# A change to a kernel

A Trainium2 kernel in raw Bass. Each change is traced through the code before it is run; then its result is given, and at the end why.

## The inputs

From the reference program:

~~~python
kernel_name = 'mk_xattn_ffn_d1_seqx_r8_f67cd1'
~~~

The reference program's inputs, by name, type and shape:

~~~text
x: float32 [16, 128, 256]
ctx_2048: float32 [16, 128, 256]
L0_xattn_ln_w: float32 [256]
L0_xattn_ln_b: float32 [256]
L0_xattn_wq: float32 [2048, 256]
L0_xattn_wq_scale: float32 []
L0_xattn_q_in_scale: float32 [256]
L0_xattn_wqx: float32 [2048, 256]
L0_xattn_wqx_scale: float32 []
L0_xattn_qx_in_scale: float32 [256]
L0_xattn_wk: float32 [1024, 256]
L0_xattn_wk_scale: float32 []
L0_xattn_k_in_scale: float32 [256]
L0_xattn_wv: float32 [1024, 256]
L0_xattn_wv_scale: float32 []
L0_xattn_v_in_scale: float32 [256]
L0_xattn_w_kv_x: float32 [2048, 256]
L0_xattn_qln_w: float32 [128]
L0_xattn_qln_b: float32 [128]
L0_xattn_kln_w: float32 [128]
L0_xattn_kln_b: float32 [128]
L0_xattn_qxln_w: float32 [128]
L0_xattn_qxln_b: float32 [128]
L0_xattn_kxln_w: float32 [128]
L0_xattn_kxln_b: float32 [128]
L0_xattn_wproj: float32 [256, 4096]
L0_xattn_proj_w_scale: float32 []
L0_xattn_proj_in_scale: float32 []
L0_xattn_proj_smooth: float32 [4096]
L0_ffn_gate_w: float32 [8, 256]
L0_ffn_w1: float32 [8, 512, 256]
L0_ffn_w2: float32 [8, 256, 512]
L0_ffn_w3: float32 [8, 512, 256]
~~~

## The kernel

This version passes the check below. Parts that the changes do not touch are left out, as marked.

~~~python
import numpy as np
import concourse.bass as bass
from concourse import mybir
from collections import namedtuple
from contextlib import ExitStack
B, S, H = 16, 128, 256
D, NH, G = 128, 16, 8
E_, F_ = 8, 512
P = 128
KC = H // P
UH = 4
UG = UH * G // NH
HALF = NH // UH
NU = 2 * HALF
QW, KW = UH * D, UG * D
NL = UH + UG
LW = NL * D
CORE, CROSS = 0, 1
R_SUM, R_STAT, R_T, R_LOGIT, R_TOP, R_RANK, R_PLACE, R_SEND0, R_SEND1 = 6, 7, 0, 1, 2, 3, 4, 4, 6
U_XQX, U_XT = 1, 2
PEELED = 3
L_NORM, L_QKT, L_SCORE, L_PT, L_HEAD, L_QUANT, L_OUT = 1, 2, 3, 4, 5, 6, 7
FC = F_ // P
T_ALL = B * S
K_TOP = 2
REG = T_ALL + P
NT = K_TOP * T_ALL // P + E_ - 1
SPARE = E_ - 1
RW = H + 2
EPS = 1e-5
FP8_MAX = 448.0
FP8_TINY = 2.0 ** -6
SCORE = float(1.0 / np.sqrt(D))
WS = 16.0
C_LNW, C_LNB, C_IN, C_SMOOTH = 0, KC, 2 * KC, 2 * KC + 4 * KC
C_LN = C_SMOOTH + 2 * NH
C_S = C_LN + 8
C_E = C_S + 6
C_BASE = C_E + E_
C_TILE = C_BASE + E_
C_P = C_TILE + NT
C_DEST = C_P + 1
NCST = C_DEST + B * K_TOP
V_Q, V_K, V_V, V_QX = range(4)
def attention(nc: bass.Bass, m, x, ctxT, wunit, wpunit, wup, wdown, gateT, tri, pads, cst, eye):
    h_all, ident, c_sb, w_hi, w_lo, wp_hi, wp_lo, cntb = m.h_all, m.ident, m.c_sb, m.w_hi, m.w_lo, m.wp_hi, m.wp_lo, m.cntb
    fp32, f16, bf16, u16 = mybir.dt.float32, mybir.dt.float16, mybir.dt.bfloat16, mybir.dt.uint16
    u32, i32 = mybir.dt.uint32, mybir.dt.int32
    ALU, ACT, AX = mybir.AluOpType, mybir.ActivationFunctionType, mybir.AxisListType
    with ExitStack() as es:
        def sb(name, shape, dt=fp32):
            return es.enter_context(nc.sbuf_tensor(name, shape, dt))
        def ps(name, shape, dt=fp32):
            return es.enter_context(nc.psum_tensor(name, shape, dt))
        def sem(name):
            return es.enter_context(nc.semaphore(name))
        mark = sb("mark", [P, 1])
        pmark = sb("pmark", [P, K_TOP])
        rin = sb("rin", [P, 4 * KC])
        rsm = sb("rsm", [P, 2 * NH])
        ws = sb("ws", [P, 2, NL])
        epsw = sb("epsw", [P, 2, NL])
        neghalf = sb("neghalf", [P, NL])
        psc = sb("psc", [P, 1])
        w_raw = sb("w_raw", [P, 2, KC, QW + 2 * KW])
        wp_raw = sb("wp_raw", [P, 2, UH, H])
        w_sum = sb("w_sum", [P, 2, KC * NL])
        w_mean = sb("w_mean", [P, 2, KC * NL])
        xst = sb("xst", [P, 6])
        xmv = sb("xmv", [P, 2])
        xr = sb("xr", [P, 2])
        xc = sb("xc", [P, H])
        tT = sb("tT", [P, KC, P])
        xy = sb("xy", [P, 3 * KC, P])
        xyb = sb("xyb", [P, 3 * KC, P], bf16)
        xm = sb("xm", [P, 3 * KC, P], bf16)
        xs = sb("xs", [P, 3 * KC, P], bf16)
        xq = sb("xq", [P, 4, KC, P], bf16)
        ctx_raw = sb("ctx_raw", [P, KC, P])
        ctx_hi = sb("ctx_hi", [P, KC, P], f16)
# ... lines 81 to 107 left out
        hmv = sb("hmv", [P, 2])
        hr = sb("hr", [P, 2])
        row = sb("row", [P, RW])
        x2T = sb("x2T", [P, KC, P])
# ... lines 112 to 121 left out
        rank = sb("rank", [P, 2, E_])
        place = sb("place", [P, E_])
        placed = sb("placed", [P, K_TOP, E_])
        posf = sb("posf", [P, K_TOP])
# ... lines 126 to 137 left out
        names = ("half_ok c_in x0_in x_in w_in0 w_in1 ctx_in setup rsm_ok wscaled wsummed wmeaned wcentred w_hi_ok w_lo_ok wp_lo_ok "
                 "xstat xmean xvar xfac xc_ok xT_ok tT_ok xdiv xclip xmask xmagic xadd xq_core xq_cross "
                 "ctx_hi_ok ctx_ok proj copied squared summed var fac normed qkT_ps qkT_ok "
                     "scores maxed negmax exped inverted probs pT_ps pT_ok heads y_ok clipped masked magic added catq_ok "
                     "attn h_ok r_in h_st h_mv h_var h_fac x2_ok x2T_ps x2T_ok lg_ps lg_ok top_ok topi_ok topf_ok dl_ok ed_ok "
                 "den_ok p0_ok p1_ok chosen_ok member_ok rank_ps rank_ok place_ok count_ok placed_ok posf_ok pos_ok "
                 "tail_ok tail0 tail1 sent0 sent1 padf_ok padi_ok pads_in pads_sent spare_in "
# ... lines 145 to 147 left out
        def need(eng, sm, b, k):
            if isinstance(b, int):
                if NU * b + k > 0:
                    eng.wait_ge(sm, min(NU * b + k, NU * B))
            else:
                eng.wait_ge(sm, b * NU + k)
        def need_b(eng, sm, b, k=0, per=1):
            if isinstance(b, int):
                if per * (b + k) > 0:
                    eng.wait_ge(sm, per * (b + k))
            else:
                eng.wait_ge(sm, b * per + per * k)
        def live(b, k):
            return not isinstance(b, int) or 0 <= NU * b + k < B * NU
        def has(b):
            return not isinstance(b, int) or 0 <= b < B
        def batches(eng, slot):
            for b in range(PEELED):
                for u in range(NU):
                    slot(b, u)
            with eng.Fori(PEELED, B - 1) as b:
                for u in range(NU):
                    slot(b, u)
            for n in range(NU * (B - 1), NU * (B + 1) + R_SEND1 + 1):
                slot(n // NU, n % NU)
        block = es.enter_context(nc.Block())
# ... lines 174 to 191 left out
            def expert_up(e):
                sp.dma_start(w_raw[:, e % 2, :, :].rearrange("p c n -> p (c n)"), wup[e]).then_inc((s.xw_in0, s.xw_in1)[e % 2], 16)
            def expert_down(e):
                sp.dma_start(wp_raw[:, e % 2, :, :].rearrange("p c n -> p (c n)"), wdown[e]).then_inc((s.xp_in0, s.xp_in1)[e % 2], 16)
# ... lines 196 to 215 left out
        def _(pe):
            def input_transposed(bx):
                need_b(pe, s.xc_ok, bx, 1)
                for c in range(KC):
                    last = nc.tensor.transpose(ps_kT[:, KW + c * P:KW + (c + 1) * P], xc[:, c * P:(c + 1) * P], ident[:, :])
                last.then_inc(s.xT_ok, 1)
            def routing(b, u):
                if u == R_T and has(b - 2):
                    need(pe, s.qkT_ok, b, u - L_QKT)
                    need_b(pe, s.x2_ok, b, -1)
                    for c in range(KC):
                        last = nc.tensor.transpose(ps_kT[:, KW + c * P:KW + (c + 1) * P], row[:, c * P:(c + 1) * P], ident[:, :])
                    last.then_inc(s.x2T_ps, 1)
                if u == R_LOGIT and has(b - 2):
                    need_b(pe, s.x2T_ok, b, -1)
                    for c in range(KC):
                        last = nc.tensor.matmul(ps_kT[:, KW:KW + E_], x2T[:, c, :], gate[:, c, :], start=(c == 0), stop=(c == KC - 1))
                    last.then_inc(s.lg_ps, 1)
                if u == R_LOGIT + 1 and has(b - 2):
                    need_b(pe, s.lg_ok, b, -1)
                if u == R_RANK and has(b - 2):
                    need_b(pe, s.member_ok, b, -1)
                    nc.tensor.matmul(ps_kT[:, KW:KW + E_], upper[:, :], member[:, :], start=True, stop=True)
                    nc.tensor.matmul(ps_kT[:, KW + E_:KW + 2 * E_], ones[:, :], member[:, :], start=True, stop=True).then_inc(s.rank_ps, 1)
                if u == R_RANK + 1 and has(b - 2):
                    need_b(pe, s.rank_ok, b, -1)
            def slot(b, u):
                k = u - L_SCORE
                if live(b, k):
                    need(pe, s.qkT_ok, b, k + 1)
# ... lines 246 to 250 left out
                    last.then_inc(s.scores, 1)
                if live(b, u):
                    if isinstance(b, int) and b == 0:
                        pe.wait_ge(s.w_hi_ok, u + 1)
                        pe.wait_ge(s.w_lo_ok, u + 1)
                        pe.wait_ge(s.wp_lo_ok, u + 1)
                    if u == 0:
                        need_b(pe, s.xq_core, b, 1)
                    if u == HALF:
                        need_b(pe, s.xq_cross, b, 1)
                        need_b(pe, s.ctx_ok, b, 1)
                    need(pe, s.copied, b, u)
                    cross = u >= HALF
                    def project(dst, version, lo, w):
                        for c in range(KC):
                            for half, wt in enumerate((w_hi, w_lo)):
                                last = nc.tensor.matmul(dst, xq[:, version, c, :], wt[:, u, c, lo:lo + w],
                                                        start=(c == 0 and half == 0), stop=(c == KC - 1 and half == 1))
                        return last
                    last = project(ps_q[:, :], V_QX if cross else V_Q, 0, QW)
                    if not cross:
                        project(ps_kv[:, 0:KW], V_K, QW, KW)
                        last = project(ps_kv[:, KW:2 * KW], V_V, QW + KW, KW)
                    else:
                        for c in range(KC):
                            for i, (a, w) in enumerate(((ctx_hi, w_hi), (ctx_hi, w_lo), (ctx_lo, w_hi))):
                                last = nc.tensor.matmul(ps_kv[:, :], a[:, c, :], w[:, u, c, QW:QW + 2 * KW],
                                                        start=(c == 0 and i == 0), stop=(c == KC - 1 and i == 2))
                    last.then_inc(s.proj, 1)
                k = u - L_PT
                if live(b, k):
                    need(pe, s.probs, b, k + 1)
                    need(pe, s.pT_ok, b, k)
                    for j in range(UH):
                        last = nc.tensor.transpose(ps_pT[:, j * P:(j + 1) * P], pp[:, k % 2, j, :], ident[:, :])
                    last.then_inc(s.pT_ps, 1)
                k = u - L_QKT
                if live(b, k):
                    need(pe, s.normed, b, k + 1)
                    need(pe, s.qkT_ok, b, k)
                    if u == 2 and isinstance(b, int) and b == 0:
                        need_b(pe, s.tT_ok, 0, 1)
                    if u == U_XT + 1 and has(b + 1):
                        need_b(pe, s.tT_ok, b, 2)
                    routing(b, u)
                    if u == U_XT and has(b + 1):
                        input_transposed(b + 1)
                    for j in range(NL):
                        dst = ps_qT[:, j * P:(j + 1) * P] if j < UH else ps_kT[:, (j - UH) * P:(j - UH + 1) * P]
                        last = nc.tensor.transpose(dst, qn[:, k % 2, j * P:(j + 1) * P], ident[:, :])
                    last.then_inc(s.qkT_ps, 1)
                else:
                    routing(b, u)
                k = u - L_OUT
                if live(b, k):
                    uu = k % NU
                    need(pe, s.catq_ok, b, k + 1)
                    if uu == 0:
                        need_b(pe, s.h_ok, b, 0)
                    for j in range(UH):
                        for half, wt in enumerate((wp_hi, wp_lo)):
                            last = nc.tensor.matmul(ps_y[:, 0:H], catq[:, k % 2, j * P:(j + 1) * P], wt[:, uu, j, :],
                                                    start=(uu == 0 and j == 0 and half == 0),
                                                    stop=(uu == NU - 1 and j == UH - 1 and half == 1))
                    last.then_inc(s.attn, 1)
                k = u - L_HEAD
                if live(b, k):
                    need(pe, s.pT_ok, b, k + 1)
                    need(pe, s.copied, b, k + 1)
                    need(pe, s.y_ok, b, k)
                    per = UH // UG
                    for g in range(UG):
                        last = nc.tensor.matmul(ps_o[:, g * per * P:(g + 1) * per * P], vv[:, k % NU, g * D:(g + 1) * D],
                                                pT[:, k % 2, g * per:(g + 1) * per, :], start=True, stop=True)
                    last.then_inc(s.heads, 1)
            pe.wait_ge(s.c_in, 32)
            pe.wait_ge(s.r_in, 32)
            input_transposed(0)
            batches(pe, slot)
        @block.scalar
        def _(act):
            def col(i):
                return c_sb[:, i:i + 1]
            def input_evacuated(bx):
                need_b(act, s.xT_ok, bx, 1)
                need_b(act, s.xdiv, bx, 0, 2)
                for c in range(KC):
                    last = nc.scalar.activation(tT[:, c, :], ps_kT[:, KW + c * P:KW + (c + 1) * P], ACT.Identity,
                                                bias=col(C_LNB + c), scale=col(C_LNW + c))
                last.then_inc(s.tT_ok, 1)
            def high_parts(u):
                act.wait_ge(s.wcentred, u + 1)
                nc.scalar.activation(wp_hi[:, u, :, :], wp_raw[:, u % 2, :, :], ACT.Copy)
                nc.scalar.activation(w_hi[:, u, :, :], w_raw[:, u % 2, :, :], ACT.Copy).then_inc(s.w_hi_ok, 1)
            def expert_high_parts(n):
                e = n - NU * (B - 1) - 1
                if 0 <= e < E_:
                    act.wait_ge((s.xw_in0, s.xw_in1)[e % 2], 16 * (e // 2 + 1))
                    act.wait_ge(s.proj, NU * (B - 1) + e + 1)
                    nc.scalar.activation(w_hi[:, e, :, :], w_raw[:, e % 2, :, :], ACT.Copy, scale=WS).then_inc(s.xw_hi, 1)
                e -= L_OUT
                if 0 <= e < E_:
                    act.wait_ge((s.xp_in0, s.xp_in1)[e % 2], 16 * (e // 2 + 1))
                    act.wait_ge(s.attn, NU * (B - 1) + e + 1)
                    nc.scalar.activation(wp_hi[:, e, :, :], wp_raw[:, e % 2, :, :], ACT.Copy, scale=WS).then_inc(s.xp_hi, 1)
            def routing(b, u):
                if u == R_T and has(b - 2):
                    need_b(act, s.x2T_ps, b, -1)
                    nc.scalar.activation(x2T[:, :, :], ps_kT[:, KW:KW + KC * P].rearrange("p (c s) -> p c s", c=KC),
                                         ACT.Copy).then_inc(s.x2T_ok, 1)
                if u == R_LOGIT and has(b - 2):
                    need_b(act, s.lg_ps, b, -1)
                    nc.scalar.activation(lg[:, :], ps_kT[:, KW:KW + E_], ACT.Copy).then_inc(s.lg_ok, 1)
                if u == R_RANK and has(b - 2):
                    need_b(act, s.rank_ps, b, -1)
                    nc.scalar.activation(rank[:, :, :].rearrange("p a e -> p (a e)"), ps_kT[:, KW:KW + 2 * E_], ACT.Copy).then_inc(s.rank_ok, 1)
                    need_b(act, s.dl_ok, b, -1)
                    nc.scalar.activation(ed[:, :], dl[:, :], ACT.Exp).then_inc(s.ed_ok, 1)
                if u == R_SEND0 and has(b - 2):
                    need_b(act, s.tail_ok, b, -1)
                    nc.scalar.activation(row[:, H:RW], tail[:, 0, :], ACT.Copy).then_inc(s.tail0, 1)
                if u == R_SEND1 and has(b - 2):
                    need_b(act, s.sent0, b, -1, 16)
                    nc.scalar.activation(row[:, H:RW], tail[:, 1, :], ACT.Copy).then_inc(s.tail1, 1)
            def slot(b, u):
# ... lines 376 to 379 left out
                if u == 1 and live(b, 0):
                    need_b(act, s.ctx_in, b, 1, 16)
                    need(act, s.proj, b, 0)
                    nc.scalar.activation(ctx_hi[:, :, :], ctx_raw[:, :, :], ACT.Copy).then_inc(s.ctx_hi_ok, 1)
                k = u - L_SCORE
                if live(b, k):
                    need(act, s.negmax, b, k + 1)
# ... lines 387 to 392 left out
                if live(b, u):
# ... lines 394 to 399 left out
                    nc.scalar.activation(vv[:, u, :], ps_kv[:, KW:2 * KW], ACT.Copy).then_inc(s.copied, 1)
                k = u - L_PT
                if live(b, k):
                    need(act, s.pT_ps, b, k + 1)
                    need(act, s.heads, b, k - 1)
                    nc.scalar.activation(pT[:, k % 2, :, :], ps_pT[:, :], ACT.Copy).then_inc(s.pT_ok, 1)
                k = u - L_QKT
                if live(b, k):
                    o = C_LN + 4 * (1 if k % NU >= HALF else 0)
# ... lines 409 to 411 left out
                    nc.scalar.activation(qkT[:, k % 2, QW:LW], ps_kT[:, 0:KW], ACT.Identity, bias=col(o + 3),
                                         scale=col(o + 2)).then_inc(s.qkT_ok, 1)
                    if u == U_XT and has(b + 1):
                        input_evacuated(b + 1)
                routing(b, u)
                k = u - L_HEAD
                if live(b, k):
                    need(act, s.heads, b, k + 1)
# ... lines 420 to 431 left out
        def _(dve):
            def scaled(dst, src, col_, **kw):
                return nc.vector.tensor_scalar(dst, src, col_, None, ALU.mult, **kw)
            def col(i):
                return c_sb[:, i:i + 1]
# ... lines 437 to 454 left out
            def low_parts(u):
                dve.wait_ge(s.w_hi_ok, u + 1)
                nc.vector.tensor_tensor(w_lo[:, u, :, :], w_raw[:, u % 2, :, :], w_hi[:, u, :, :], ALU.subtract).then_inc(s.w_lo_ok, 1)
            def expert_low_parts(n):
                e = n - NU * (B - 1) - 1
                if 0 <= e < E_:
                    dve.wait_ge(s.xw_hi, e + 1)
                    nc.vector.scalar_tensor_tensor(out=w_lo[:, e, :, :], in0=w_raw[:, e % 2, :, :], scalar=WS, in1=w_hi[:, e, :, :],
                                                   op0=ALU.mult, op1=ALU.subtract).then_inc(s.xw_lo, 1)
                e -= L_OUT
                if 0 <= e < E_:
                    dve.wait_ge(s.xp_hi, e + 1)
                    nc.vector.scalar_tensor_tensor(out=wp_lo[:, e, :, :], in0=wp_raw[:, e % 2, :, :], scalar=WS, in1=wp_hi[:, e, :, :],
                                                   op0=ALU.mult, op1=ALU.subtract).then_inc(s.xp_lo, 1)
            def statistics(b):
                need_b(dve, s.h_ok, b, 0)
                nc.vector.memset(mark[:, :], 0.0)
                nc.vector.bn_stats(hst[:, :], h_all[:, b - 1, :]).then_inc(s.h_st, 1)
                need_b(dve, s.h_st, b, 0)
                nc.vector.memset(mark[:, :], 0.0)
                nc.vector.bn_aggr(hmv[:, :], hst[:, :]).then_inc(s.h_mv, 1)
                need_b(dve, s.h_mv, b, 0)
                nc.vector.tensor_scalar(hr[:, 0:1], hmv[:, 1:2], EPS, None, ALU.add).then_inc(s.h_var, 1)
            def choice(b):
                need_b(dve, s.lg_ok, b, -1)
                nc.vector.memset(mark[:, :], 0.0)
                nc.vector.max(top[:, :], lg[:, :]).then_inc(s.top_ok, 1)
                need_b(dve, s.top_ok, b, -1)
                need_b(dve, s.ed_ok, b, -2)
                nc.vector.tensor_tensor(dl[:, :], top[:, 1:2], top[:, 0:1], ALU.subtract).then_inc(s.dl_ok, 1)
                nc.vector.max_index(topi[:, :], top[:, :], lg[:, :]).then_inc(s.topi_ok, 1)
                need_b(dve, s.topi_ok, b, -1)
                nc.vector.tensor_copy(topf[:, :], topi[:, :]).then_inc(s.topf_ok, 1)
                need_b(dve, s.topf_ok, b, -1)
                shape = [P, K_TOP, E_]
                nc.vector.tensor_tensor(chosen[:, :, :], topf[:, 0:K_TOP].unsqueeze(2).to_broadcast(shape),
                                        c_sb[:, C_E:C_E + E_].unsqueeze(1).to_broadcast(shape), ALU.is_equal).then_inc(s.chosen_ok, 1)
                need_b(dve, s.chosen_ok, b, -1)
                nc.vector.tensor_tensor(member[:, :], chosen[:, 0, :], chosen[:, 1, :], ALU.add).then_inc(s.member_ok, 1)
            def placing(b):
                need_b(dve, s.rank_ok, b, -1)
                nc.vector.tensor_tensor(place[:, :], rank[:, 0, :], cntb[:, :], ALU.add).then_inc(s.place_ok, 1)
                need_b(dve, s.ed_ok, b, -1)
                nc.vector.tensor_scalar(den[:, :], ed[:, :], 1.0, WS, ALU.add, ALU.mult).then_inc(s.den_ok, 1)
# ... lines 499 to 502 left out
                shape = [P, K_TOP, E_]
                nc.vector.tensor_tensor(placed[:, :, :], chosen[:, :, :], place[:, :].unsqueeze(1).to_broadcast(shape),
                                        ALU.mult).then_inc(s.placed_ok, 1)
                need_b(dve, s.p0_ok, b, -1)
# ... lines 507 to 517 left out
            def input_statistics(bx):
                dve.wait_ge(s.x0_in if isinstance(bx, int) and bx == 0 else s.x_in, 16)
                nc.vector.bn_stats(xst[:, :], h_all[:, bx, :]).then_inc(s.xstat, 1)
                need_b(dve, s.xstat, bx, 1)
                nc.vector.memset(mark[:, :], 0.0)
                nc.vector.bn_aggr(xmv[:, :], xst[:, :]).then_inc(s.xmean, 1)
                need_b(dve, s.xmean, bx, 1)
                nc.vector.tensor_scalar(xr[:, 0:1], xmv[:, 1:2], 1.0 + EPS, EPS * EPS, ALU.mult, ALU.add).then_inc(s.xvar, 1)
            def input_normalised(bx):
                need_b(dve, s.xfac, bx, 1)
                need_b(dve, s.xT_ok, bx, 0)
                nc.vector.tensor_scalar(xc[:, :], h_all[:, bx, :], xmv[:, 0:1], xr[:, 1:2], ALU.subtract, ALU.mult).then_inc(s.xc_ok, 1)
            def input_quantised(bx, done, *steps):
                core = done is s.xq_core
                v, nv = (V_Q, 3) if core else (V_QX, 1)
                n = nv * KC
                def after(sm):
                    if isinstance(bx, int):
                        dve.wait_ge(sm, 2 * bx + (1 if core else 2))
                    else:
                        dve.wait_ge(sm, bx * 2 + (1 if core else 2))
                if 0 in steps:
                    need_b(dve, s.tT_ok, bx, 1)
                    scales = rin[:, v * KC:(v + nv) * KC].rearrange("p (v c) -> p v c", c=KC)
                    nc.vector.tensor_tensor(xy[:, 0:n, :].rearrange("p (v c) s -> p v c s", c=KC),
                                            tT[:, :, :].unsqueeze(1).to_broadcast([P, nv, KC, P]),
                                            scales.unsqueeze(3).to_broadcast([P, nv, KC, P]), ALU.mult).then_inc(s.xdiv, 1)
                if 1 in steps:
                    after(s.xdiv)
                    nc.vector.tensor_scalar(xyb[:, 0:n, :], xy[:, 0:n, :], FP8_MAX, -FP8_MAX, ALU.min, ALU.max).then_inc(s.xclip, 1)
                if 2 in steps:
                    after(s.xclip)
                    nc.vector.tensor_scalar(xm[:, 0:n, :].bitcast(u16), xyb[:, 0:n, :].bitcast(u16), 0x7F80, None,
                                            ALU.bitwise_and).then_inc(s.xmask, 1)
                if 3 in steps:
                    after(s.xmask)
                    nc.vector.tensor_scalar(xm[:, 0:n, :], xm[:, 0:n, :], FP8_TINY, 24.0, ALU.max, ALU.mult).then_inc(s.xmagic, 1)
                if 4 in steps:
                    after(s.xmagic)
                    nc.vector.tensor_tensor(xs[:, 0:n, :], xyb[:, 0:n, :], xm[:, 0:n, :], ALU.add).then_inc(s.xadd, 1)
                if 5 in steps:
                    after(s.xadd)
                    need(dve, s.proj, bx, HALF - NU if core else 0)
                    dst = (xq[:, 0:3, :, :] if core else xq[:, 3:4, :, :]).rearrange("p v c s -> p (v c) s")
                    nc.vector.tensor_tensor(dst, xs[:, 0:n, :], xm[:, 0:n, :], ALU.subtract).then_inc(done, 1)
            def inputs(b, u, place):
                if has(b):
                    if (u, place) == (0, 1):
                        input_quantised(b, s.xq_cross, 0)
                    if (u, place) == (0, 2):
                        input_quantised(b, s.xq_cross, 1)
                    if (u, place) == (1, 1):
                        input_quantised(b, s.xq_cross, 2)
                    if (u, place) == (2, 0):
                        input_quantised(b, s.xq_cross, 3)
                    if (u, place) == (2, 1):
                        input_quantised(b, s.xq_cross, 4)
                    if (u, place) == (2, 2):
                        input_quantised(b, s.xq_cross, 5)
                if has(b + 1):
                    if (u, place) == (U_XQX, 2):
                        input_statistics(b + 1)
                    if (u, place) == (U_XT, 0):
                        input_normalised(b + 1)
                    if (u, place) == (3, 1):
                        input_quantised(b + 1, s.xq_core, 0)
                    if (u, place) == (3, 2):
                        input_quantised(b + 1, s.xq_core, 1)
                    if (u, place) == (4, 1):
                        input_quantised(b + 1, s.xq_core, 2)
                    if (u, place) == (5, 1):
                        input_quantised(b + 1, s.xq_core, 3)
                    if (u, place) == (5, 2):
                        input_quantised(b + 1, s.xq_core, 4)
                    if (u, place) == (7, 1):
                        input_quantised(b + 1, s.xq_core, 5)
            def slot(b, u):
                if isinstance(b, int) and b == 0:
                    if u + 1 < NU:
                        low_parts(u + 1)
                    if u + 2 < NU:
                        weights(u + 2)
                if isinstance(b, int):
                    expert_low_parts(NU * b + u)
                k = u - L_QKT
                if live(b, k):
                    need(dve, s.fac, b, k + 1)
                    need(dve, s.qkT_ps, b, k - 1)
                    nc.vector.tensor_tensor(qn[:, k % 2, :].rearrange("p (h d) -> p h d", d=D),
                                            raw[:, k % 2, :].rearrange("p (h d) -> p h d", d=D),
                                            sfac[:, :].unsqueeze(2).to_broadcast([P, NL, D]), ALU.mult).then_inc(s.normed, 1)
                inputs(b, u, 0)
                ko, ks, kv = u - L_QUANT, u - L_SCORE, u - L_NORM
                kind = CROSS if kv % NU >= HALF else CORE
                if live(b, ks):
                    need(dve, s.scores, b, ks + 1)
                    nc.vector.tensor_reduce(smax[:, ks % 2, :], ps_s[:, :].rearrange("p (h t) -> p h t", t=P), AX.X,
                                            ALU.max).then_inc(s.maxed, 1)
                if live(b, ko):
                    need(dve, s.y_ok, b, ko + 1)
                    nc.vector.tensor_scalar(yb[:, :], y32[:, ko % 2, :, :].rearrange("p h t -> p (h t)"), FP8_MAX, -FP8_MAX,
                                            ALU.min, ALU.max).then_inc(s.clipped, 1)
                if live(b, ko):
                    need(dve, s.clipped, b, ko + 1)
                    nc.vector.tensor_scalar(ym[:, :].bitcast(u16), yb[:, :].bitcast(u16), 0x7F80, None,
                                            ALU.bitwise_and).then_inc(s.masked, 1)
                if live(b, ks):
                    need(dve, s.maxed, b, ks + 1)
                    need(dve, s.exped, b, ks - 1)
                    nc.vector.tensor_scalar(nmax[:, ks % 2, :], smax[:, ks % 2, :], -SCORE, None, ALU.mult).then_inc(s.negmax, 1)
                if live(b, ko):
                    need(dve, s.masked, b, ko + 1)
                    nc.vector.tensor_scalar(ym[:, :], ym[:, :], FP8_TINY, 24.0, ALU.max, ALU.mult).then_inc(s.magic, 1)
                if u == R_T and has(b - 2):
                    need_b(dve, s.h_fac, b, -1)
                    need_b(dve, s.sent1, b, -2, 16)
                    need_b(dve, s.x2T_ps, b, -2)
                    nc.vector.tensor_scalar(row[:, 0:H], h_all[:, b - 2, :], hmv[:, 0:1], hr[:, 1:2], ALU.subtract,
                                            ALU.mult).then_inc(s.x2_ok, 1)
                inputs(b, u, 1)
                if live(b, kv):
                    need(dve, s.squared, b, kv + 1)
                    nc.vector.tensor_reduce(ssum[:, :], sq[:, :].rearrange("p (h d) -> p h d", d=D), AX.X,
                                            ALU.add).then_inc(s.summed, 1)
                if live(b, ko):
                    need(dve, s.magic, b, ko + 1)
                    nc.vector.tensor_tensor(ya[:, :], yb[:, :], ym[:, :], ALU.add).then_inc(s.added, 1)
                if live(b, kv):
                    need(dve, s.summed, b, kv + 1)
                    need(dve, s.fac, b, kv)
                    nc.vector.scalar_tensor_tensor(out=svar[:, :], in0=ssum[:, :], scalar=1.0 / D, in1=epsw[:, kind, :],
                                                   op0=ALU.mult, op1=ALU.add).then_inc(s.var, 1)
                if live(b, ko):
                    need(dve, s.added, b, ko + 1)
                    need(dve, s.attn, b, ko - 1)
                    nc.vector.tensor_tensor(catq[:, ko % 2, :], ya[:, :], ym[:, :], ALU.subtract).then_inc(s.catq_ok, 1)
                if live(b, ks):
                    need(dve, s.exped, b, ks + 1)
                    need(dve, s.probs, b, ks - 1)
                    nc.vector.reciprocal(rinv[:, ks % 2, :], esum[:, ks % 2, :]).then_inc(s.inverted, 1)
                if u == R_SUM and has(b - 1):
                    need(dve, s.attn, b, 0)
                    h = h_all[:, b - 1, :]
                    nc.vector.scalar_tensor_tensor(out=h, in0=ps_y[:, 0:H], scalar=psc[:, :], in1=h,
                                                   op0=ALU.mult, op1=ALU.add).then_inc(s.h_ok, 1)
                if u == R_STAT and has(b - 1):
                    statistics(b)
                if u == R_TOP and has(b - 2):
                    choice(b)
                if u == R_PLACE and has(b - 2):
                    placing(b)
                inputs(b, u, 2)
            dve.wait_ge(s.c_in, 32)
            nc.vector.reciprocal(rsm[:, :], c_sb[:, C_SMOOTH:C_SMOOTH + 2 * NH])
            nc.vector.reciprocal(rin[:, :], c_sb[:, C_IN:C_IN + 4 * KC])
            nc.vector.tensor_tensor(psc[:, :], col(C_S + 4), col(C_S + 5), ALU.mult)
            nc.vector.memset(ws[:, CROSS, UH:NL], 1.0)
            for kind, lo, n, c in ((CORE, 0, UH, C_S), (CORE, UH, UG, C_S + 1), (CROSS, 0, UH, C_S + 3)):
                last = nc.vector.tensor_copy(ws[:, kind, lo:lo + n], col(c).to_broadcast([P, n]))
            last.then_inc(s.rsm_ok, 1)
            dve.wait_ge(s.rsm_ok, 1)
            nc.vector.tensor_scalar(rsm[:, 0:NH], rsm[:, 0:NH], col(C_S + 2), None, ALU.mult).then_inc(s.rsm_ok, 1)
            nc.vector.tensor_tensor(epsw[:, :, :], ws[:, :, :], ws[:, :, :], ALU.mult).then_inc(s.setup, 1)
            dve.wait_ge(s.setup, 1)
            nc.vector.reciprocal(epsw[:, :, :], epsw[:, :, :]).then_inc(s.setup, 1)
            dve.wait_ge(s.setup, 2)
            nc.vector.tensor_scalar(epsw[:, :, :], epsw[:, :, :], EPS, None, ALU.mult).then_inc(s.setup, 1)
            dve.wait_ge(s.setup, 3)
            nc.vector.tensor_copy(cntb[:, :], c_sb[:, C_BASE:C_BASE + E_]).then_inc(s.setup, 1)
            nc.vector.memset(ones[:, :], 1.0)
            input_statistics(0)
            weights(0)
            input_normalised(0)
            weights(1)
            input_quantised(0, s.xq_core, 0, 1, 2, 3, 4, 5)
            low_parts(0)
            dve.wait_ge(s.r_in, 32)
            nc.vector.tensor_copy(upper[:, :], upper32[:, :])
            batches(dve, slot)
            dve.wait_ge(s.count_ok, B)
            nc.vector.tensor_scalar(padf[:, :], cntb[:, :], col(C_P), None, ALU.add).then_inc(s.padf_ok, 1)
            dve.wait_ge(s.padf_ok, 1)
            nc.vector.tensor_copy(padi[:, :], padf[:, :]).then_inc(s.padi_ok, 1)
        @block.gpsimd
        def _(pool):
            def input_factor(bx):
                need_b(pool, s.xvar, bx, 1)
                nc.gpsimd.tensor_tensor(xr[:, 1:2], xr[:, 0:1], neghalf[:, 0:1], ALU.pow).then_inc(s.xfac, 1)
            def send(k, done):
                nc.gpsimd.tensor_tensor(pmark[:, k:k + 1], neghalf[:, 0:1], neghalf[:, 0:1], ALU.mult)
                nc.gpsimd.indirect_dma_start(out=m.rows[:, :], out_offset=bass.IndirectOffsetOnAxis(ap=posi[:, k:k + 1], axis=0),
                                             in_=row[:, :], in_offset=None).then_inc(done, 16)
            def centred(u):
                pool.wait_ge(s.wmeaned, u + 1)
                for c in range(KC):
                    v = w_raw[:, u % 2, c, 0:LW].rearrange("p (h d) -> p h d", d=D)
                    m = w_mean[:, u % 2, c * NL:(c + 1) * NL].unsqueeze(2).to_broadcast([P, NL, D])
                    last = nc.gpsimd.tensor_tensor(v, v, m, ALU.subtract)
                last.then_inc(s.wcentred, 1)
            def low_parts(u):
                pool.wait_ge(s.w_hi_ok, u + 1)
                nc.gpsimd.tensor_tensor(wp_lo[:, u, :, :], wp_raw[:, u % 2, :, :], wp_hi[:, u, :, :], ALU.subtract).then_inc(s.wp_lo_ok, 1)
            def slot(b, u):
                if isinstance(b, int) and b == 0:
                    if u + 1 < NU:
                        low_parts(u + 1)
                    if u + 2 < NU:
                        centred(u + 2)
                k = u - L_NORM
                if live(b, k):
                    need(pool, s.var, b, k + 1)
                    need(pool, s.normed, b, k)
                    nc.gpsimd.tensor_tensor(sfac[:, :], svar[:, :], neghalf[:, :], ALU.pow).then_inc(s.fac, 1)
                if u == 1 and live(b, 0):
                    need_b(pool, s.ctx_hi_ok, b, 1)
                    nc.gpsimd.tensor_tensor(ctx_lo[:, :, :], ctx_raw[:, :, :], ctx_hi[:, :, :], ALU.subtract).then_inc(s.ctx_ok, 1)
                k = u - L_SCORE
                if live(b, k):
                    need(pool, s.inverted, b, k + 1)
                    need(pool, s.exped, b, k + 1)
                    nc.gpsimd.tensor_tensor(pp[:, k % 2, :, :], pp[:, k % 2, :, :],
                                            rinv[:, k % 2, :].unsqueeze(2).to_broadcast([P, UH, P]),
                                            ALU.mult).then_inc(s.probs, 1)
                if live(b, u):
                    need(pool, s.copied, b, u + 1)
                    need(pool, s.summed, b, u)
                    nc.gpsimd.tensor_tensor(sq[:, :], raw[:, u % 2, :], raw[:, u % 2, :], ALU.mult).then_inc(s.squared, 1)
                if u == U_XQX and has(b + 1):
                    input_factor(b + 1)
                if u == R_STAT and has(b - 1):
                    need_b(pool, s.h_var, b, 0)
                    nc.gpsimd.tensor_tensor(hr[:, 1:2], hr[:, 0:1], neghalf[:, 0:1], ALU.pow).then_inc(s.h_fac, 1)
                if u == R_SEND0 and has(b - 2):
                    need_b(pool, s.tail0, b, -1)
                    need_b(pool, s.pos_ok, b, -1)
                    send(0, s.sent0)
                if u == R_SEND1 and has(b - 2):
                    need_b(pool, s.tail1, b, -1)
                    send(1, s.sent1)
            nc.gpsimd.memset(neghalf[:, :], -0.5).then_inc(s.half_ok, 1)
            pool.wait_ge(s.half_ok, 1)
            input_factor(0)
            centred(0)
            centred(1)
            low_parts(0)
            batches(pool, slot)
            pool.wait_ge(s.padi_ok, 1)
            pool.wait_ge(s.pads_in, 16)
            pool.wait_ge(s.sent0, 16 * B)
            pool.wait_ge(s.sent1, 16 * B)
            for e in range(E_):
                nc.gpsimd.indirect_dma_start(out=m.rows[:, :], out_offset=bass.IndirectOffsetOnAxis(ap=padi[:, e:e + 1], axis=0),
                                             in_=padrow[:, e, :], in_offset=None).then_inc(s.pads_sent, 16)
            pool.wait_ge(s.pads_sent, 16 * E_)
def experts(nc: bass.Bass, m, out):
    fp32, f16, i32 = mybir.dt.float32, mybir.dt.float16, mybir.dt.int32
    ALU, ACT, AX = mybir.AluOpType, mybir.ActivationFunctionType, mybir.AxisListType
    R = 4
    L_UP, L_HT, L_DOWN = 1, 2, 3
    LAST = NT + L_DOWN
    ROUNDS = NT // R
    with ExitStack() as es:
        def sb(name, shape, dt=fp32):
            return es.enter_context(nc.sbuf_tensor(name, shape, dt))
        def ps(name, shape, dt=fp32):
            return es.enter_context(nc.psum_tensor(name, shape, dt))
        cnt = sb("t_cnt", [P, E_])
        half = sb("t_half", [P, E_])
        tiles = sb("t_tiles", [P, E_])
        scan = [sb(f"t_scan{i}", [P, E_]) for i in range(3)]
        skip = sb("t_skip", [P, E_])
        past = sb("t_past", [P, NT, E_])
        jump = sb("t_jump", [P, NT, E_])
        expf = sb("t_expf", [P, NT])
        rowf = sb("t_rowf", [P, NT])
        rowg = sb("t_rowg", [P, NT])
        expi = sb("t_expi", [P, NT], i32)
        rowi = sb("t_rowi", [P, NT], i32)
        xg = sb("t_xg", [P, R, RW])
        xT_hi = sb("t_xT_hi", [P, 2, KC, P], f16)
        xT_lo = sb("t_xT_lo", [P, 2, KC, P], f16)
        sg = sb("t_sg", [P, 2, F_])
        hf = sb("t_hf", [P, 2, F_])
        hT_hi = sb("t_hT_hi", [P, 2, FC, P], f16)
        hT_lo = sb("t_hT_lo", [P, 2, FC, P], f16)
        y = sb("t_y", [P, R, H])
        meta = sb("t_meta", [P, R, 2])
        dest = sb("t_dest", [P, R], i32)
        pmark = sb("t_mark", [P, 1])
        yy = sb("t_yy", [P, R, K_TOP, H])
# ... lines 808 to 812 left out
        names = ("cnt_ok half_ok tiles_ok scan0 scan1 scan2 skip_ok past_ok jump_ok expf_ok rowf_ok rowg_ok exp_ok row_ok "
                 "in0 in1 in2 in3 xT_ps x_hi x_lo g_ok u_ok silu h_ok hT_ps h_hi h_lo down y_ok meta_ok dest_ok marked sent0 sent1 sent2 sent3 "
                 "y_in0 y_in1 y_in2 y_in3 sum0 sum1 stored").split()
        s = namedtuple("Semaphores", names)(*[es.enter_context(nc.semaphore("t_" + name)) for name in names])
# ... lines 817 to 819 left out
        def need(eng, sm, r, k, per=1):
            if isinstance(r, int):
                if R * r + k > 0:
                    eng.wait_ge(sm, per * min(R * r + k, NT))
            else:
                eng.wait_ge(sm, r * (R * per) + per * k)
        def live(r, k):
            return not isinstance(r, int) or 0 <= R * r + k < NT
        def at(r, k):
            return R * r + k if isinstance(r, int) else r * R + k
        def rounds(eng, slot, last):
            for n in range(2 * R):
                slot(n // R, n % R)
            with eng.Fori(2, ROUNDS) as r:
                for u in range(R):
                    slot(r, u)
            for n in range(R * ROUNDS, last):
                slot(n // R, n % R)
# ... lines 838 to 840 left out
            def slot(r, u):
                if live(r, u):
                    start = sp.value_load(rowi[0:1, bass.ds(at(r, u), 1)], min_val=0, max_val=E_ * REG + (SPARE - 1) * P)
                    need(sp, s.xT_ps, r, u - R + 1)
                    need(sp, s.meta_ok, r, u - R + 1)
                    sp.dma_start(xg[:, u, :], m.rows[bass.ds(start, P), :]).then_inc(x_in[u], 16)
# ... lines 847 to 856 left out
        def _(pe):
            def slot(r, u):
                k = u - L_UP
                if live(r, k):
                    e = pe.value_load(expi[0:1, bass.ds(at(r, k), 1)], min_val=0, max_val=E_ - 1)
                    need(pe, s.x_hi, r, k + 1)
                    need(pe, s.x_lo, r, k + 1)
                    need(pe, s.h_ok, r, k - 1)
                    for first, bank, done in ((0, ps_g, s.g_ok), (1, ps_u, s.u_ok)):
                        for c in range(KC):
# ... lines 867 to 877 left out
                if live(r, k):
                    need(pe, s.h_ok, r, k + 1)
                    need(pe, s.h_lo, r, k)
                    for f in range(FC):
# ... lines 882 to 897 left out
        def _(act):
            def slot(r, u):
                k = u - L_UP
                if live(r, k):
                    need(act, s.g_ok, r, k + 1)
                    need(act, s.h_ok, r, k - 1)
                    nc.scalar.activation(sg[:, k % 2, :], ps_g[k % 2][:, :], ACT.Silu, scale=1.0 / WS).then_inc(s.silu, 1)
                if live(r, u):
# ... lines 906 to 928 left out
        def _(dve):
            def c(lo, n):
                return m.c_sb[:, lo:lo + n]
# ... lines 932 to 961 left out
            def slot(r, u):
                k = u - L_UP
                if live(r, k):
# ... lines 965 to 967 left out
                    nc.vector.scalar_tensor_tensor(out=hf[:, k % 2, :], in0=sg[:, k % 2, :], scalar=1.0 / WS, in1=ps_u[k % 2][:, :],
                                                   op0=ALU.mult, op1=ALU.mult).then_inc(s.h_ok, 1)
                if live(r, u):
                    need(dve, s.x_hi, r, u + 1)
# ... lines 972 to 989 left out
            for b in range(B):
# ... lines 991 to 994 left out
                nc.vector.tensor_tensor(h, h, yy[:, b % R, 1, :], ALU.add).then_inc(s.sum1, 1)
        @block.gpsimd
        def _(pool):
            def slot(r, u):
                k = u - L_DOWN
                if live(r, k):
                    need(pool, s.y_ok, r, k + 1)
                    need(pool, s.dest_ok, r, k + 1)
                    need(pool, s.marked, r, k)
                    nc.gpsimd.tensor_tensor(pmark[:, 0:1], m.ident[:, 0:1], m.ident[:, 0:1], ALU.mult).then_inc(s.marked, 1)
                    nc.gpsimd.indirect_dma_start(out=m.ybuf[:, :], out_offset=bass.IndirectOffsetOnAxis(ap=dest[:, k % R:k % R + 1], axis=0),
                                                 in_=y[:, k % R, :], in_offset=None).then_inc(sent[k % R], 16)
            rounds(pool, slot, LAST)
def build(nc: bass.Bass, x, ctxT, wunit, wpunit, wup, wdown, gateT, tri, pads, cst, eye, out):
    fp32, f16 = mybir.dt.float32, mybir.dt.float16
    with ExitStack() as es:
        def sb(name, shape, dt=fp32):
            return es.enter_context(nc.sbuf_tensor(name, shape, dt))
        names = "h_all ident c_sb w_hi w_lo wp_hi wp_lo cntb rows ybuf"
        m = namedtuple("Memory", names)(
# ... lines 1015 to 1022 left out
            nc.dram_tensor("rows", (E_ * REG + SPARE * P, RW), fp32).ap(),
            nc.dram_tensor("ybuf", (K_TOP * T_ALL + (E_ + SPARE) * P, H), fp32).ap(),
# ... lines 1025 to 1027 left out
def _layout(a):
    def chunks(w):
        o, i = w.shape
        return w.T.reshape(i // P, P, o).transpose(1, 0, 2)
    A = {k.replace("L0_xattn_", ""): np.asarray(v) for k, v in a.items()}
# ... lines 1033 to 1043 left out
    def cols(v):
        return v.reshape(-1, P).T
# ... lines 1046 to 1049 left out
    def const(v):
        return np.broadcast_to(np.asarray(v, np.float32), (P, len(v)))
# ... lines 1052 to 1063 left out
def kernel(**inputs):
# ... lines 1065 to 1068 left out
    for name, a in _layout(inputs).items():
        a = np.ascontiguousarray(a)
        arrays[f"in_{name}"] = a
        args[name] = nc.dram_tensor(f"in_{name}", a.shape, mybir.dt.from_np(a.dtype), kind="ExternalInput").ap()
    args["out"] = nc.dram_tensor("out_0", (B, S, H), mybir.dt.float32, kind="ExternalOutput").ap()
# ... lines 1074 to 1077 left out
~~~

## The check

Each version is built for the chip and then run in the instruction-level simulator with its race detector on. The run must end, and the outputs must be finite and agree with the reference within bounds. A version can fail by a data race, a semaphore race, a deadlock, NaN or inf, wrong values, a read of memory that it has not written, or a refusal by the build. The simulator fills memory that was never written with NaN and refuses most reads of bytes that still belong to an earlier tile.

## Change 1, to the kernel above

~~~diff
--- before.py
+++ after.py
@@ -16,10 +16,10 @@
 NL = UH + UG
 LW = NL * D
 CORE, CROSS = 0, 1
-R_SUM, R_STAT, R_T, R_LOGIT, R_TOP, R_RANK, R_PLACE, R_SEND0, R_SEND1 = 6, 7, 0, 1, 2, 3, 4, 4, 6
+R_SUM, R_STAT, R_T, R_LOGIT, R_TOP, R_RANK, R_PLACE, R_SEND0, R_SEND1 = 7, 0, 1, 2, 3, 4, 5, 5, 7
 U_XQX, U_XT = 1, 2
 PEELED = 3
-L_NORM, L_QKT, L_SCORE, L_PT, L_HEAD, L_QUANT, L_OUT = 1, 2, 3, 4, 5, 6, 7
+L_NORM, L_QKT, L_SCORE, L_PT, L_HEAD, L_QUANT, L_OUT = 1, 2, 4, 5, 6, 7, 8
 FC = F_ // P
 T_ALL = B * S
 K_TOP = 2
@@ -577,7 +577,7 @@
                 if has(b + 1):
                     if (u, place) == (U_XQX, 2):
                         input_statistics(b + 1)
-                    if (u, place) == (U_XT, 0):
+                    if (u, place) == (U_XT, 1):
                         input_normalised(b + 1)
                     if (u, place) == (3, 1):
                         input_quantised(b + 1, s.xq_core, 0)
@@ -660,8 +660,8 @@
                     h = h_all[:, b - 1, :]
                     nc.vector.scalar_tensor_tensor(out=h, in0=ps_y[:, 0:H], scalar=psc[:, :], in1=h,
                                                    op0=ALU.mult, op1=ALU.add).then_inc(s.h_ok, 1)
-                if u == R_STAT and has(b - 1):
-                    statistics(b)
+                if u == R_STAT and has(b - 2):
+                    statistics(b - 1)
                 if u == R_TOP and has(b - 2):
                     choice(b)
                 if u == R_PLACE and has(b - 2):
@@ -738,15 +738,15 @@
                     nc.gpsimd.tensor_tensor(pp[:, k % 2, :, :], pp[:, k % 2, :, :],
                                             rinv[:, k % 2, :].unsqueeze(2).to_broadcast([P, UH, P]),
                                             ALU.mult).then_inc(s.probs, 1)
+                if u == U_XQX and has(b + 1):
+                    input_factor(b + 1)
+                if u == R_STAT and has(b - 2):
+                    need_b(pool, s.h_var, b, -1)
+                    nc.gpsimd.tensor_tensor(hr[:, 1:2], hr[:, 0:1], neghalf[:, 0:1], ALU.pow).then_inc(s.h_fac, 1)
                 if live(b, u):
                     need(pool, s.copied, b, u + 1)
                     need(pool, s.summed, b, u)
                     nc.gpsimd.tensor_tensor(sq[:, :], raw[:, u % 2, :], raw[:, u % 2, :], ALU.mult).then_inc(s.squared, 1)
-                if u == U_XQX and has(b + 1):
-                    input_factor(b + 1)
-                if u == R_STAT and has(b - 1):
-                    need_b(pool, s.h_var, b, 0)
-                    nc.gpsimd.tensor_tensor(hr[:, 1:2], hr[:, 0:1], neghalf[:, 0:1], ALU.pow).then_inc(s.h_fac, 1)
                 if u == R_SEND0 and has(b - 2):
                     need_b(pool, s.tail0, b, -1)
                     need_b(pool, s.pos_ok, b, -1)
~~~

### Trace

1. Hunks in order.
 - Constants: R_SUM 6→7, R_STAT 7→0, R_T 0→1, R_LOGIT 1→2, R_TOP 2→3, R_RANK 3→4, R_PLACE and R_SEND0 4→5, R_SEND1 6→7. L_SCORE..L_OUT go from 3..7 to 4..8. L_NORM=1, L_QKT=2, U_XT=2 and U_XQX=1 stay. This touches the slot numbers of every engine, and through them `qkT`, `ps_y`, `catq`, `ps_kT` and `row`.
 - `inputs`: `input_normalised(b + 1)` moves from place 0 to place 1 of slot U_XT (`xc`, `xc_ok`).
 - DVE `slot`: `statistics(b - 1)` under `has(b - 2)` (`hst`, `hmv`, `hr`, `h_st`, `h_mv`, `h_var`).
 - Pool `slot`: `input_factor` and the `h_fac` power move before the `sq` product; the `h_var` wait goes from (b,0) to (b,-1).

2. Sizes. D=128, UH=4, UG=2, HALF=4, NU=8, KW=256, NL=6. Slot n is (n//8, n%8). `batches` ends at `NU * (B + 1) + R_SEND1 + 1` = 136+8 = 144, so n reaches 143 = (17,7). That is where batch 15's second send falls with R_SEND1=7. The tail is long enough.

3. `qkT` has two buffers (`k % 2`), and scores now trail their transposes by two slots. Does ScalarE overwrite a buffer still being read? In slot n PE issues scores of unit n-4, then the transposes of unit n-2, then `last.then_inc(s.qkT_ps, 1)`. ScalarE writes the K part of `qkT` for unit n-2 into the same buffer. Its wait is in the lines left out (409 to 411). If that wait is on `qkT_ps`, the Trainium skill's TensorE page says matmuls start and complete in program order, so the increment would follow the scores. The printed lines show no fault here, but they do not settle the wait.

4. `vv` has eight slots. Unit k is written at slot k and read by heads at k+6; it is rewritten at k+8. ScalarE itself waits in slot k+7 on `need(act, s.heads, b, k - 1)` and on `heads` in its L_HEAD block of slot k+6, so the reuse at k+8 is ordered.

5. The moved `input_normalised`. At slot (0,2), place 1, DVE waits `xfac` ≥ 2. Pool gives it in slot (0,1) by `input_factor(1)`, after `xvar` ≥ 2 from DVE at (0,1) place 2. Does DVE, before that place, need something Pool now issues after `input_factor`? In slot 1 DVE's kv is 0 and needs `squared` ≥ 1, which Pool gives in slot 0. There is no cycle. PE's `input_transposed(1)` in slot 2 needs `xc_ok` ≥ 2; DVE reaches it through `fac` ≥ 1 and, in later batches, scores, which PE issues at the top of its slot. That closes too.

6. The output projection with L_OUT=8. In PE `slot`:
 `k = u - L_OUT`, `if live(b, k):`, `uu = k % NU`, `need(pe, s.catq_ok, b, k + 1)`, `if uu == 0: need_b(pe, s.h_ok, b, 0)`.
 Under the old value 7, uu is 0 at u=7, k=0: unit 0 of batch b itself, and the wait is `h_ok` ≥ b, the sums of batches 0..b-1. Now uu is 0 at u=0, k=-8: unit 0 of batch b-1, and the wait is still `h_ok` ≥ b.
 First trips: (0,0) gives `live(0,-8)` as 0 ≤ -8, false, and all of batch 0 stays out. (1,0) gives 8·1-8=0, live. `catq_ok` needs 8-8+1=1, which DVE can give in slot (0,7), where ko = 7-7 = 0. Then `need_b(pe, s.h_ok, 1, 0)` waits for `h_ok` ≥ 1.

7. Who gives `h_ok`? The printed increment is on DVE: `if u == R_SUM and has(b - 1):` then `need(dve, s.attn, b, 0)` and `.then_inc(s.h_ok, 1)`. The first is at (1,7), with `attn` ≥ 8. `attn` is incremented by `last.then_inc(s.attn, 1)` at the end of PE's block, after each unit's matmuls. Unit 0's block of batch 0 stands behind the wait of step 6, so `attn` is 0. PE needs `h_ok` 1, which needs `attn` 8, which needs PE past that wait. Is the wait skipped at small b? `per * (b + k) > 0` is 1 > 0, so it is issued. Is batch 1 inside the Fori? PEELED=3, so it is peeled and the integer branch holds.
 The passing constants also fix the count: one `h_ok` per batch, with R_SUM at (b,6) following unit 7's output at slot 8(b-1)+14 = (b,6). No unseen increment fits that use. The cycle does not depend on timing.

8. Is anything raced before PE reaches (1,0)? Slots 0 to 7 carry no routing, since that needs `has(b - 2)`, b ≥ 2. Statistics likewise starts at b=2. The warm-up accesses are those of steps 3 to 5; none is shown unordered.

9. Remaining places. Routing in `ps_kT[:, KW:]` from b=2: in slot 2 PE runs `routing(b, 2)`, the logit matmul into `ps_kT[:, KW:KW + E_]`, and then `input_transposed(b + 1)` into the same columns, since U_XT is also 2. The wait on `lg_ok` is at `u == R_LOGIT + 1`, now slot 3. So the transposes may hit the bank while ScalarE still has `lg` to copy. ScalarE even runs `input_evacuated` before its routing in that slot. That would be a race or wrong logits, met first at (2,2).

10. Statistics at (b,0) for batch b-2: `statistics(b - 1)` waits `h_ok` ≥ b-1 and reads `h_all[:, b - 2, :]`, which is summed at (b-1,7). Pool's `need_b(pool, s.h_var, b, -1)` asks b-1, the count given by then. These counts agree; DVE's `row` write at u=1 asks `h_fac` ≥ b-1, also consistent.

11. Correction to step 3: its open wait does not matter for the ranking unless it races early. The printed lines name none, so the claim there stays limited to possible.

12. Ranking. The `h_ok`/`attn` cycle at slot (1,0) holds on every schedule and comes before the `ps_kT` clash at (2,2), which is never reached. The forecast is that PE stops on `h_ok` ≥ 1, DVE then stops on its own waits for PE's work, and the run cannot end.

Verdict before the run: it deadlocks (chance of passing: 2 in 100).

### Result

The version deadlocked.

~~~text
DeadlockException: Deadlock detected!
simulate(): machine quiescent with 24 timeline(s) still parked — deadlock:
  core 0 I-2307: parked on SemWait { wait: SyncWait { sync_type: semaphore, id: 149, ant_name: Some("heads"), wait_mode: sem_ge_imm, wait_value: Some(3), wait_reg: None }, receive_overhead_ns: 4 }
  core 0 I-3688: parked on SemWait { wait: SyncWait { sync_type: semaphore, id: 141, ant_name: Some("scores"), wait_mode: sem_ge_imm, wait_value: Some(6), wait_reg: None }, receive_overhead_ns: 7 }
  core 0 I-404: parked on SemWait { wait: SyncWait { sync_type: semaphore, id: 157, ant_name: Some("h_ok"), wait_mode: sem_ge_imm, wait_value: Some(1), wait_reg: None }, receive_overhead_ns: 29 }
[cut]
~~~

## Trying a fix

Steps 6 and 7 found this: I-404, parked on `h_ok` at 1, is the wait at (1,0); the parks on `heads` 3 and `scores` 6 are likely its followers. The wait must ask `b - 1`. Step 9's clash goes with `U_XT` at 3. The message is cut.

~~~diff
--- before.py
+++ after.py
@@ -18,5 +18,5 @@
 CORE, CROSS = 0, 1
 R_SUM, R_STAT, R_T, R_LOGIT, R_TOP, R_RANK, R_PLACE, R_SEND0, R_SEND1 = 7, 0, 1, 2, 3, 4, 5, 5, 7
-U_XQX, U_XT = 1, 2
+U_XQX, U_XT = 1, 3
 PEELED = 3
 L_NORM, L_QKT, L_SCORE, L_PT, L_HEAD, L_QUANT, L_OUT = 1, 2, 4, 5, 6, 7, 8
@@ -307,5 +307,5 @@
                     need(pe, s.catq_ok, b, k + 1)
                     if uu == 0:
-                        need_b(pe, s.h_ok, b, 0)
+                        need_b(pe, s.h_ok, b, -1)
                     for j in range(UH):
                         for half, wt in enumerate((wp_hi, wp_lo)):
~~~

At (1,0) no sum is asked; at (b,0) the sum of (b-1,7) is. Slots 1 to 5 of `ps_kT` regain the old order: rows, logits, input, ranks. The new risk is slot 3, where `xc` is made just before DVE waits on `tT_ok`; the printed lines close that without a cycle. The left-out `qkT` and weight-load waits remain uncertain, but a pass is more likely than not. Chance of passing: 80 in 100.

The patched version passed the check.

The run confirms both edits together; neither ran alone, and the patched version was not run on a chip. The `h_ok` edit cures the deadlock: the wait keeps `ps_y` guarded and asks only for a sum already reachable. The `U_XT` edit removes the clash of step 9. In slot 3 the path from `xc` to `tT_ok` also runs through ScalarE's left-out lines, so the printed lines alone do not close it; the pass shows no cycle there. Given up is a slot of lead for `input_transposed`. Keeping `U_XT` at 2 could be done with PE's `lg_ok` wait and ScalarE's `lg` copy moved ahead of it.

## Why change 1 failed

The rule comes from the code: a wait must ask for a count that work outside its own shadow can supply. With `L_OUT` 7, unit 0 of batch b fell at (b,7), after batch b-1 was summed at (b,6), so the same line was safe. A chip would hang too (not run): the cycle is in the program's own semaphore waits.

The trace in hindsight. Steps 6 and 7 decided it, and both hold. Step 7's claim that no unseen `h_ok` increment exists was inferred; the parked wait and the pass fit it.

Step 3 left the `qkT` wait open in left-out lines. The patched version passed with the new lag, so no fault showed there, though which wait orders the reuse remains unprinted.

Step 9's second fault is real in the code but was not run by itself. ScalarE runs `input_evacuated`, which waits on `xT_ok`, before it copies `lg`, so wherever `has(b + 1)` holds the logits are always overwritten first. The patched version lacks it: `U_XT` 3 puts `input_transposed` in slot 3, after the `lg_ok` wait at `R_LOGIT + 1`.

To carry over. When a pipeline lag reaches the number of slots per batch, as `L_OUT` 8 does with NU 8, recompute which batch each stage handles in the slot, and check that every per-batch wait counts only work that can finish without that wait having passed.
